# A change to a kernel

A Trainium2 kernel in raw Bass. Each change is traced through the code before it is run; then its result is given, and at the end why.

## The inputs

The reference program's inputs, by name, type and shape:

~~~text
x: float32 [1, 1024, 128]
ctx_1024: float32 [1, 6404, 128]
g_xattn: float32 [1]
g_ffn: float32 [1]
L0_xattn_Wq: float32 [128, 128]
L0_xattn_Wkv: float32 [16, 128]
L0_xattn_Wc: float32 [128, 128]
L0_ffn_rW1: float32 [128, 512]
L0_ffn_rb1: float32 [512]
L0_ffn_rW2: float32 [512, 512]
L0_ffn_rb2: float32 [512]
L0_ffn_rW3: float32 [512, 8]
L0_ffn_rb3: float32 [8]
L0_ffn_eW1: float32 [8, 128, 512]
L0_ffn_eb1: float32 [8, 512]
L0_ffn_eW2: float32 [8, 512, 128]
L0_ffn_eb2: float32 [8, 128]
~~~

## The kernel

This version passes the check below. Parts that the changes do not touch are left out, as marked.

~~~python
from contextlib import ExitStack
import concourse.bass as bass
from concourse import mybir
F32 = mybir.dt.float32
F32R = mybir.dt.float32r
BF16 = mybir.dt.bfloat16
U32 = mybir.dt.uint32
ALU = mybir.AluOpType
ACT = mybir.ActivationFunctionType
AX = mybir.AxisListType
P = 128
D = 128
TOK = 1024
NT = TOK // P
M = 6404
PAIRS = M // 2
NKV = -(-PAIRS // P)
TAIL = PAIRS - (NKV - 1) * P
H, DH = 16, 8
HALF = 512
NL = TOK // HALF
SCALE = 1.0 / (DH ** 0.5)
EPS = 1e-5
HID = 4 * D
KH = HID // P
E, TOPK = 8, 2
CAP = int(TOK / E * 1.25)
SLOTS = E * CAP
NS = SLOTS // P
NG, GH = 4, 4
RS = 32
W = 256
NQ = TOK // W
TQ = W // P
HB = HALF // W
NCH = 8
CH_ENDS = [2 * -(-PAIRS * (c + 1) // (2 * NCH)) for c in range(NCH)]
CHUNKS = [(0 if c == 0 else CH_ENDS[c - 1], CH_ENDS[c]) for c in range(NCH)]
CHUNK = max(e - b for b, e in CHUNKS)
MID = CHUNKS[NCH // 2][0]
NKG = -(-PAIRS // HALF)
LOWEST = -3.0e38
SEARCHED = NT - 2
STEP = CHUNKS[1][1] - CHUNKS[1][0]
LEAD = 5
FAR = 16384.0
def program(nc, x, ctx_mem, g_xattn, g_ffn, Wq, Wkv, Wc, rW1, rb1, rW2, rb2, rW3, rb3, eW1, eb1, eW2, eb2, out):
# ... lines 48 to 51 left out
    with ExitStack() as stack:
        def sb(name, shape, dt=F32):
            return stack.enter_context(nc.sbuf_tensor(name, shape, dt))
        def sem(name):
            return stack.enter_context(nc.semaphore(name))
        ps = stack.enter_context(nc.psum_tensor("ps", [P, 8 * HALF], F32))
        def bank(b, n=1):
            return ps[:, b * HALF:(b + n) * HALF]
# ... lines 60 to 63 left out
        consts = sb("consts", [P, HALF])
        C_WQ, C_WC, C_WKV, C_B, C_ROW = 0, 128, 256, 272, 320
# ... lines 66 to 86 left out
        def sba(name, shape, dt=F32):
            return attention.enter_context(nc.sbuf_tensor(name, shape, dt))
# ... lines 89 to 98 left out
        kd_blk = sba("kd_blk", [P, GH, HALF], F32R)
        q_rows = sba("q_rows", [P, NG, TOK], F32R)
        with ExitStack() as early:
            gain = early.enter_context(nc.sbuf_tensor("gain", [P, 3, CHUNK], F32))
            q_nat = early.enter_context(nc.sbuf_tensor("q_nat", [P, NT, D], F32))
            sel_hi = early.enter_context(nc.sbuf_tensor("sel_hi", [P, H, RS], F32R))
            sel_lo = early.enter_context(nc.sbuf_tensor("sel_lo", [P, H, RS], F32R))
            pick_p = early.enter_context(nc.sbuf_tensor("pick_p", [P, NT, P], BF16))
        k_blk = sba("k_blk", [P, GH, TOK], F32R)
# ... lines 108 to 118 left out
        at = sba("at", [P, 2], U32)
# ... lines 120 to 125 left out
        id_row = sba("id_row", [P, TOK])
# ... lines 127 to 148 left out
        weight_v = sba("weight_v", [P, NT])
        k_a = sba("k_a", [P, 2, P], F32R)
        rr = sba("rr", [P, 1])
        ge = sba("ge", [P, 8])
        k_low = sba("k_low", [P, 1])
        k_sgn = sba("k_sgn", [P, 1])
        k_one = sba("k_one", [P, 1])
        v_ext = sba("v_ext", [P, NT, RS])
        mx = sba("mx", [P, NT, H])
        nm_hi = shared[0:H, 0:TOK]
        nm_lo = shared[0:H, TOK:2 * TOK]
        kd_a = shared[:, 2 * TOK:2 * TOK + HALF]
        chosen = kd_blk[:].bitcast(F32)[:, 0:2, 0:CHUNK]
        m_rows = [nc.dram_tensor(f"m_rows{i}", [P * NCH, CHUNK], F32) for i in range(SEARCHED)]
        kv_flat = kv_nat[:].rearrange("p t two d -> p (t two d)")
        m_all = (kv_flat[:, 0:PAIRS], kv_flat[:, PAIRS:2 * PAIRS])
        probs = [s[:, 0:GH * W].rearrange("p (j l) -> p j l", j=GH)
                 for s in (kv_flat, kv_flat[:, GH * W:], kv_flat[:, 20 * W:], id_row)]
        av = kv_flat[:, 8 * W:16 * W].rearrange("p (a g l) -> p a g l", a=2, g=NG)
        mem = kv_flat[:, 16 * W:16 * W + TOK].rearrange("p (t d) -> p t d", t=NT)
        memT = kv_flat[:, 16 * W + TOK:16 * W + 2 * TOK]
        memT_d = kv_flat[:, 16 * W + 2 * TOK:16 * W + 2 * TOK + HALF]
        rise = kv_flat[:, 16 * W:16 * W + 4 * HALF].rearrange("p (b k) -> p b k", b=4)
        rden = sba("rden", [P, H])
        att = sba("att", [P, D])
        attT = sba("attT", [P, P])
        attention.close()
        routed = sb("routed", [P, NS, D])
        dT = sb("dT", [P, SLOTS])
        hh = sb("hh", [P, 2, KH, CAP])
        eoT = sb("eoT", [P, SLOTS])
        with ExitStack() as hidden:
            h1 = hidden.enter_context(nc.sbuf_tensor("h1", [P, KH, TOK], F32))
            h2 = hidden.enter_context(nc.sbuf_tensor("h2", [P, KH, TOK], F32))
        get = sb("get", [P, NS, TOK], F32R)
        r8 = sb("r8", [P, NT, E])
        m8 = sb("m8", [P, NT, 8])
# ... lines 186 to 220 left out
        xn_rows = nc.dram_tensor("xn_rows", [TOK, D], F32)
# ... lines 222 to 231 left out
        s_qhi = sem("q_hi_ready"); s_qlo = sem("q_lo_ready")
        s_kvT = sem("kv_transposed"); s_khi = sem("kvt_hi_ready"); s_klo = sem("kvt_lo_ready")
        s_sc = sem("scores_ready"); s_scd = sem("score_gains_product"); s_rl = sem("gains_ready"); s_qn = sem("q_nat_ready"); s_pair = [sem("pair0_gathered"), sem("pair1_gathered")]; s_kd = sem("pairs_differenced"); s_qnp = sem("q_nat_product"); s_dots = sem("pair_products_ready"); s_kz = sem("key_blocks_zeroed"); s_scu = sem("scores_used"); s_idx = sem("idx_ready")
        s_diag = sem("diag_ready"); s_row = sem("id_row_product"); s_rowc = sem("id_row_copied")
        s_q4 = sem("q_rows_product"); s_qa = sem("q_rows_ready"); s_cr = sem("best_chunk_ready"); s_mst = [sem(f"m_rows_stored{i}") for i in range(SEARCHED)]; s_ch = [sem("chunk0_gathered"), sem("chunk1_gathered")]; s_own = sem("own_row_ready"); s_at = sem("winning_pair_ready"); s_dot = sem("dot_ready"); s_hits = sem("hits_ready")
        s_first = sem("first_ready"); s_slot = sem("slots_product"); s_pk = sem("picks_ready")
        s_rows = sem("rows_product"); s_count = sem("row_count_ready"); s_idxc = sem("row_list_ready")
        s_mem = [sem(f"mem_gathered{j}") for j in range(4)]
        s_mT = sem("mem_transposed"); s_mTs = sem("memT_copied"); s_mkv = sem("mkv_product")
        s_ka = sem("keys_rounded"); s_kb = sem("mkv_ready"); s_md = sem("memT_differences"); s_kdp = sem("key_differences_product"); s_kda = sem("key_differences_rounded"); s_kdb = sem("key_difference_blocks"); s_p1d = sem("rises_product"); s_p1r = sem("rises_ready")
        s_p1 = sem("logits_for_max_ready"); s_p1u = sem("logits_for_max_used")
        s_nmrow = [sem(f"minus_max_row{L}") for L in range(NQ)]
        s_lg = sem("logits_ready"); s_ex = sem("probs_ready"); s_avd = sem("av_done"); s_avc = sem("av_copied")
        s_avT = sem("av_transposed"); s_att = sem("att_ready"); s_attT = sem("att_transposed"); s_attTs = sem("attT_copied")
        s_wc = sem("projected"); s_x1 = sem("x1_ready")
        s_dve = sem("dve_step"); s_dveb = sem("dve_attention_step"); s_pool = sem("pool_step")
        s_h1 = sem("h1_products"); s_h1s = sem("h1_ready"); s_h2 = sem("h2_products"); s_h2s = sem("h2_ready")
        s_rz = sem("router_columns_zeroed"); s_rp = sem("router_chunk_products"); s_rps = sem("router_chunks_copied"); s_fold = sem("fold_ready")
        s_r = sem("router_logits"); s_m8 = sem("router_sorted"); s_e8 = sem("router_exp")
# ... lines 251 to 259 left out
        KV_PIECE = 5
# ... lines 261 to 264 left out
        def item_of(e, k):
            return KH * e + k + turned_for[e].stop
        def item_of_turn(t):
            e = next(e for e in range(E) if t in turned_for[e])
            return KH * e + t
        combine_at = lambda i: ((0, 1, 2, 7)[i // 2] * HALF + (i % 2) * 2 * D)
        def turned_by(c):
            return 2 * -(-CHUNKS[c][1] // HALF)
        def turns_at(c):
            upto = [4, 6, 8, 10, 11, 13, 2 * NKG, 2 * NKG]
            return range(upto[c - 1], upto[c])
        def max_jobs(T):
            jobs, together = [], 2 if T <= 4 else 1
            for i in range(NT):
                h, mine = 0, []
                while h < H:
                    w = together if i < TQ or i == TQ and len(mine) <= LEAD else 1
                    mine.append((i, (h // GH, h % GH, h % GH + w)))
                    h += w
                if i:
                    mine.insert(1, (i - 1, None))
                jobs += mine
            return jobs + [(NT - 1, None)]
        def opening_of(T):
            return max_turns(T)[0] + LEAD
        def by_rise(T, m):
            return max_jobs(T)[m][1] is not None and m < opening_of(T)
        def places(T, m):
            return 4 if m < opening_of(T) else 3 if T <= 4 else 2
        def job_bank(T, m):
            return m % places(T, m) * (1 if m >= opening_of(T) and T <= 4 else 2)
        def logit_banks(T):
            return (3, 4, 5) if T <= 4 else (4, 5)
        def weighed_at(T, u):
            b = 3 if T == 3 else 2
            return range(u - b, u) if u and u % b == 0 and u <= NQ * NG * T else range(0)
        def rises_before(T, m):
            return sum(by_rise(T, k) for k in range(m))
        def max_turns(T):
            jobs = max_jobs(T)
            return [jobs.index((TQ * (q + 1) - 1, None)) + 1 for q in range(NQ)]
        def jobs_at(T, step):
            first, last = opening_of(T), (NQ - 1) * NG * T - 2
            def upto(x):
                return first + -(-(len(max_jobs(T)) - first) * min(x + 1, last) // last)
            return range(0 if step < 0 else upto(step - 1), upto(step))
        HIDDEN_AT = {0: [(1, 0)], 1: [(1, 1), (1, 2)], 2: [(1, 3)], 4: [(2, 0)], 6: [(2, 1)], 8: [(2, 2)]}
        def by_count(eng, emit):
            with eng.register("rows_" + str(eng.engine).split(".")[-1]) as reg:
                eng.wait_ge(s_count, 1)
                eng.reg_load(reg, n_rows[0:1, 0:1])
                n = eng.snap(reg, min_val=1, max_val=TOK)
                with eng.If(n <= 3 * P):
                    emit(3)
                with eng.Else():
                    with eng.If(n <= 4 * P):
                        emit(4)
                    with eng.Else():
                        emit(NT)
# ... lines 324 to 365 left out
        def _(pool):
            n = [0]
            def link(ins):
                n[0] += 1
                ins.then_inc(s_pool, 1)
                pool.wait_ge(s_pool, n[0])
# ... lines 372 to 417 left out
            def gather_chunk(i):
                b2 = i % 2
                pool.wait_ge(s_cr, i + 1)
                pool.wait_ge(s_mst[i], 16 * NCH)
                pool.indirect_dma_start(out=chosen[:, b2, :], out_offset=None, in_=m_rows[i][:, :],
                                        in_offset=bass.IndirectOffsetOnAxis(ap=chunk_row[:, b2:b2 + 1], axis=0)
                                        ).then_inc(s_ch[b2], 16)
            def gather_pair(i):
                b2 = i % 2
                pool.wait_ge(s_at, i + 1)
                pool.indirect_dma_start(out=pair[:, b2, :], out_offset=None, in_=kv_pairs,
                                        in_offset=bass.IndirectOffsetOnAxis(ap=at[:, b2:b2 + 1], axis=0)
                                        ).then_inc(s_pair[b2], 16)
            def products_of(i):
                b2 = i % 2
                pool.wait_ge(s_pair[b2], 16 * (i // 2 + 1))
                link(pool.tensor_tensor(pair[:, b2, D:], pair[:, b2, D:], pair[:, b2, 0:D], ALU.subtract))
                pool.wait_ge(s_qn, i // 4 + 1)
                pool.tensor_tensor(pair[:, b2, 0:D], pair[:, b2, D:], q_nat[:, i, :], ALU.mult).then_inc(s_dots, 1)
            def index_of(i):
                link(pool.tensor_copy(at_f[:], at[:, i % 2:i % 2 + 1]))
                pool.wait_ge(s_dot, i + 1)
                link(pool.tensor_scalar(odd[:], dot[:, i % 2:i % 2 + 1], 0.0, None, ALU.is_gt))
                link(pool.tensor_scalar(idxf[:, i:i + 1], at_f[:], 2.0, odd[:, 0:1], ALU.mult, ALU.add))
                if i:
                    pool.wait_ge(s_row, i)
                pool.tensor_scalar(diag[:], ident[:], idxf[:, i:i + 1], None, ALU.mult).then_inc(s_diag, 1)
            def own_row(i):
                pool.wait_ge(s_rowc, i + 1)
                if i:
                    pool.wait_ge(s_hits, i)
                pool.tensor_tensor(own[:], id_row[:, i * P:(i + 1) * P], not_earlier[:], ALU.add).then_inc(s_own, 1)
            def first_of(i):
                pool.wait_ge(s_hits, i + 1)
                link(pool.tensor_tensor(hits_a[:, i:i + 1], hits_a[:, i:i + 1], hits_b[:, i:i + 1], ALU.add))
                link(pool.tensor_scalar(first[:, i:i + 1], hits_a[:, i:i + 1], 0.0, None, ALU.is_equal))
                pool.tensor_tensor(seen_f[:, i + 1:i + 2], seen_f[:, i:i + 1], first[:, i:i + 1], ALU.add
                                   ).then_inc(s_first, 1)
                pool.wait_ge(s_first, i + 1)
# ... lines 457 to 468 left out
                else:
                    index_of(i - 1)
                if i >= 2:
                    first_of(i - 2)
                if i == NT - 1:
                    own_row(i - 1)
                if i >= SEARCHED:
                    gather_pair(i)
            first_of(NT - 2)
            pool.memset(kd_blk[:].bitcast(F32), 0.0)
            def gather(T):
                pool.wait_ge(s_idxc, 1)
                for t in range(T):
                    if t >= 4:
                        pool.wait_ge(s_mT, t - 3)
                    pool.indirect_dma_start(out=mem[:, t, :], out_offset=None, in_=kv,
                                            in_offset=bass.IndirectOffsetOnAxis(ap=row_u[:, t:t + 1], axis=0)
                                            ).then_inc(s_mem[t % 4], 16)
                    if t == 2:
                        pool.memset(k_blk[:].bitcast(F32)[:, :, 0:T * P], 0.0).then_inc(s_kz, 1)
            by_count(pool, gather)
            for half in range(NL):
                pool.wait_ge(s_ve, NL + half + 1)
                t = slice(4 * half, 4 * half + 4)
                pool.tensor_tensor(rstd[:, t], var_eps[:, t], minus_half[:, t], ALU.pow).then_inc(s_rstd, 1)
            pool.wait_ge(s_x1, NT)
            link(pool.iota(tok1_i8[:], pattern=[[P, NT]], base=1, channel_multiplier=1))
            link(pool.tensor_copy(tok1[:], tok1_i8[:]))
            for k in range(4):
# ... lines 498 to 514 left out
        def _(act):
# ... lines 516 to 525 left out
            act.wait_ge(s_cT, 1)
            act.copy(consts[:, 0:D], ps[:, 3 * HALF:3 * HALF + D]).then_inc(s_cs, 1)
            def round_kv(jobs):
                for k in jobs:
                    g, part = divmod(k, 2)
                    act.wait_ge(s_kvT, k + 1)
                    cols = slice(g * HALF, min((g + 1) * HALF, PAIRS))
                    act.copy(kvt_hi[part][:, cols], ps[:, (6 + part) * HALF:(6 + part) * HALF + cols.stop - cols.start]
                             ).then_inc(s_khi, 1)
            def copy_turned(half):
                act.wait_ge(s_xT, half + 1)
                act.copy(xnT[:, half * HALF:(half + 1) * HALF], bank(q_bank[half])).then_inc(s_xTs, 1)
            def round_q(half):
                act.wait_ge(s_qp, half + 1)
                act.copy(q_hi[:, half * HALF:(half + 1) * HALF], bank(q_bank[half])).then_inc(s_qhi, 1)
            def copy_q_nat(half):
                act.wait_ge(s_qnp, half + 1)
                act.copy(q_nat[:, 4 * half:4 * half + 4, :], bank(6).rearrange("p (t e) -> p t e", t=4)).then_inc(s_qn, 1)
            round_kv([0])
            copy_turned(0)
# ... lines 546 to 548 left out
            def index_row(i):
                act.wait_ge(s_row, i + 1)
                act.copy(id_row[:, i * P:(i + 1) * P], ps[:, 6 * HALF:6 * HALF + P]).then_inc(s_rowc, 1)
            def side_jobs(i):
                g, half = (i - 1) // NL, (i - 1) % NL
                act.wait_ge(s_q4, i)
                act.copy(q_rows[:, g, half * HALF:(half + 1) * HALF], bank(7)).then_inc(s_qa, 1)
            for i in range(NT):
                for c, (start, end) in enumerate(CHUNKS):
# ... lines 558 to 575 left out
                if i == 0:
                    copy_q_nat(0)
                    act.wait_ge(s_cT, 2)
                    act.copy(consts[:, D:C_ROW + 10], ps[:, 7 * HALF + D:7 * HALF + C_ROW + 10]).then_inc(s_cs, 1)
                    act.wait_ge(s_cs, 2)
                    act.activation(gates[:], consts[:, C_ROW + E:C_ROW + E + 2], ACT.Tanh).then_inc(s_cs, 1)
                    act.wait_ge(s_const, 5)
                    act.copy(wk_rep[:, :, 0:3 * DH].rearrange("p j (r d) -> p j r d", r=3),
# ... lines 584 to 586 left out
                    for r in (0, 2):
                        act.copy(sel_hi[:, :, r * DH:(r + 1) * DH], head_dims).then_inc(s_cs, 1)
                    act.copy(sel_lo[:, :, DH:2 * DH], head_dims).then_inc(s_cs, 1)
            side_jobs(NT)
            index_row(NT - 2)
            index_row(NT - 1)
            def hidden_rows(layer, half, k):
                src, done, to, c = ((s_h1, s_h1s, h1, C_B + E * KH) if layer == 1 else
                                    (s_h2, s_h2s, h2, C_B + E * KH + KH))
                n = KH * half + k
                act.wait_ge(src, n + 1)
                act.activation(to[:, k, half * HALF:(half + 1) * HALF], bank(n % 4), ACT.Relu,
                               bias=consts[:, c + k:c + k + 1]).then_inc(done, 1)
            def attention_act(T):
                for t in range(T + 1):
                    if t < T:
                        act.wait_ge(s_mT, t + 1)
                        act.copy(memT[:, t * P:(t + 1) * P], ps[:, (t % 2) * HALF:(t % 2) * HALF + P]).then_inc(s_mTs, 1)
                    if t:
                        act.wait_ge(s_mkv, t)
                        if t >= 3:
                            act.wait_ge(s_kb, t - 2)
                        b = 2 + (t - 1) % 2
                        act.activation(k_a[:, (t - 1) % 2, :], ps[:, b * HALF:b * HALF + P], ACT.Identity,
                                       scale=k_sgn[:, 0:1], bias=k_one[:, 0:1]).then_inc(s_ka, 1)
                act.wait_ge(s_kdp, 1)
                act.activation(kd_a[:, 0:T * P // 2], ps[:, 0:T * P // 2], ACT.Identity, scale=k_sgn[:, 0:1]
                               ).then_inc(s_kda, 1)
                steps, n = NG * T, 0
                def rise_of(m):
                    if by_rise(T, m):
                        act.wait_ge(s_p1d, rises_before(T, m) + 1)
                        w = (2 if T <= 4 else 1) * T * P // 2
                        b = (job_bank(T, m) + 1) * HALF
                        act.activation(rise[:, m % 4, 0:w], ps[:, b:b + w], ACT.Relu).then_inc(s_p1r, 1)
                for m in jobs_at(T, -1):
                    rise_of(m)
                def copy_av(group):
                    q, g = divmod(group, NG)
                    act.wait_ge(s_avd, (group + 1) * T)
                    if q >= 2:
                        act.wait_ge(s_avT, TQ * (q - 1))
                    act.copy(av[:, q % 2, g, :], ps[:, 6 * HALF:6 * HALF + W]).then_inc(s_avc, 1)
                for period in range(1, NQ + 2):
                    for s in range(steps):
                        if period == NQ + 1 and s - 1 in HIDDEN_AT and s != 3:
                            for layer, k in HIDDEN_AT[s - 1]:
                                hidden_rows(layer, 0, k)
                        if period >= 2 and s >= 3 and (s - 3) % 4 == 0 and (s - 3) // 4 < TQ:
                            act.wait_ge(s_attT, TQ * (period - 2) + (s - 3) // 4 + 1)
                            act.copy(attT[:], ps[:, 7 * HALF:7 * HALF + P]).then_inc(s_attTs, 1)
                        take = jobs_at(T, (period - 1) * steps + s) if period <= NQ else ()
                        if period <= NQ:
                            u = (period - 1) * steps + s
                            if u >= len(probs):
                                act.wait_ge(s_avd, u - len(probs) + 1)
                            for b in range(GH // HB):
                                act.wait_ge(s_lg, n + 1)
                                act.activation(probs[u % len(probs)][:, b * HB:(b + 1) * HB, :], bank(logit_banks(T)[n % len(logit_banks(T))]), ACT.Exp,
                                               scale=SCALE).then_inc(s_ex, 1)
                                n += 1
                                for m in (take[(len(take) + 1) // 2:] if b else take[:(len(take) + 1) // 2]):
                                    rise_of(m)
                        u = (period - 1) * steps + s
                        if u and s % T == 0 and u // T <= NQ * NG:
                            copy_av(u // T - 1)
                        if period == NQ + 1 and s == 0:
                            act.wait_ge(s_xT, NL + 1)
                            act.copy(xnT[:, 0:HALF], bank(4)).then_inc(s_xTs, 1)
                        if period == NQ + 1 and s == 3:
                            for layer, k in HIDDEN_AT[s - 1]:
                                hidden_rows(layer, 0, k)
            by_count(act, attention_act)
            hidden_rows(2, 0, 3)
            act.wait_ge(s_xT, NL + 2)
            act.copy(xnT[:, HALF:], bank(5)).then_inc(s_xTs, 1)
            for k in range(KH):
                hidden_rows(1, 1, k)
# ... lines 665 to 668 left out
            for e in range(E + 2):
                for t in (turned_for[e] if e < E else ()):
                    act.wait_ge(s_dT, t + 1)
                    b = (3 + item_of_turn(t) % 2) * HALF
                    act.copy(dT[:, t * P:(t + 1) * P], ps[:, b:b + P]).then_inc(s_dTs, 1)
                for k in (range(KH) if e < E else ()):
                    if k == 0 and e >= 2:
# ... lines 676 to 678 left out
                    act.activation(hh[:, e % 2, k, :], ps[:, b * HALF:b * HALF + CAP], ACT.Relu,
                                   bias=consts[:, C_B + KH * e + k:C_B + KH * e + k + 1]).then_inc(s_e1s, 1)
                if e >= 2 and e - 2 in groups:
                    act.wait_ge(s_iw, 1)
                    act.wait_ge(s_eT, groups.index(e - 2) + 1)
                    for n, t in enumerate(done_with[e - 2]):
                        act.activation(eo[:, t, 0, :], ps[:, 6 * HALF + n * P:6 * HALF + (n + 1) * P], ACT.Identity,
                                       scale=info[:, 1, t:t + 1]).then_inc(s_eh, 1)
        @block.vector
        def _(dve):
            n = [0]
            def link(ins):
                n[0] += 1
                ins.then_inc(s_dve, 1)
                dve.wait_ge(s_dve, n[0])
            def normalise(src, tiles, phase):
                dve.wait_ge(s_rstd, phase)
                for i in tiles:
                    dve.tensor_scalar(xn[:, i, :], src[:, i, :], mv[:, i, 0:1], rstd[:, i:i + 1],
                                      ALU.subtract, ALU.mult).then_inc(s_xn, 1)
# ... lines 699 to 712 left out
            def kvt_lows(jobs):
                for k in jobs:
                    g, part = divmod(k, 2)
                    dve.wait_ge(s_khi, k + 1)
                    cols = slice(g * HALF, min((g + 1) * HALF, PAIRS))
                    dve.tensor_tensor(kvt_lo[part][:, cols], ps[:, (6 + part) * HALF:(6 + part) * HALF + cols.stop - cols.start],
                                      kvt_hi[part][:, cols], ALU.subtract).then_inc(s_klo, 1)
            def low_q(half):
                dve.wait_ge(s_qhi, half + 1)
                cols = slice(half * HALF, (half + 1) * HALF)
                dve.tensor_tensor(q_lo[:, cols], bank(q_bank[half]), q_hi[:, cols], ALU.subtract).then_inc(s_qlo, 1)
# ... lines 724 to 726 left out
            def dot_of(i):
                dve.wait_ge(s_dots, i + 1)
                dve.tensor_reduce(dot[:, i % 2:i % 2 + 1], pair[:, i % 2, 0:D], AX.X, ALU.add).then_inc(s_dot, 1)
            def hits_of(i):
                if i:
                    dve.wait_ge(s_diag, i + 1)
                    dve.wait_ge(s_rowc, i)
                    dve.wait_ge(s_hits, i)
                    dve.tensor_scalar(junk[:, P:P + i * P], id_row[:, 0:i * P], idxf[:, i:i + 1], 0.0, ALU.is_equal,
                                      ALU.add, accum_out=hits_a[:, i:i + 1])
                dve.wait_ge(s_own, i + 1)
                dve.tensor_scalar(junk[:, 0:P], own[:], idxf[:, i:i + 1], 0.0, ALU.is_equal, ALU.add,
                                  accum_out=hits_b[:, i:i + 1]).then_inc(s_hits, 1)
            def best_of(i, c):
                if i < SEARCHED:
                    return best[:, i % 2, 0, c:c + 1]
                return best[:, i % 2, 1 + c // 4, c % 4:c % 4 + 1]
            def find_in_chunk(i):
                b2 = i % 2
                dve.wait_ge(s_ch[b2], 16 * (i // 2 + 1))
                link(dve.max_index(at8[:, b2, 0, :], best8[:, b2, 0, :], chosen[:, b2, :]))
                dve.scalar_tensor_tensor(out=at[:, b2:b2 + 1], in0=chunk8[:, b2, 0:1], scalar=float(STEP),
                                         in1=at8[:, b2, 0, 0:1], op0=ALU.mult, op1=ALU.add).then_inc(s_at, 1)
# ... lines 750 to 834 left out
            for i in range(NT):
                dve.tensor_scalar(pick_p[:, i, :], iota1[:], slot_p[:, i:i + 1], None, ALU.is_equal).then_inc(s_pk, 1)
            dve.wait_ge(s_rows, 1)
            link(dve.tensor_copy(row_c[:].rearrange("p k t -> p (k t)"), ps[:, 5 * HALF:5 * HALF + 3 * NT]))
            n[0] += 1
# ... lines 840 to 845 left out
            def attention_dve(T):
                n = [0]
                def link(ins):
                    n[0] += 1
                    ins.then_inc(s_dveb, 1)
                    dve.wait_ge(s_dveb, n[0])
                for t in range(T):
                    n[0] += 1
                    if t:
                        dve.wait_ge(s_dveb, n[0] - 1)
                    dve.tensor_scalar(junk[:], id_row[:], row_f[:, t:t + 1], 0.0, ALU.is_equal, ALU.add,
                                      accum_out=uses[:, t:t + 1]).then_inc(s_dveb, 1)
                dve.wait_ge(s_dveb, n[0])
                link(dve.tensor_tensor(weight_v[:, 0:T], uses[:, 0:T], row_c[:, 2, 0:T], ALU.mult))
                dve.wait_ge(s_kz, 1)
                hk = T * P // 2
                for t in range(T):
                    if t == T - 1:
                        dve.wait_ge(s_mTs, T)
                        dve.tensor_tensor(memT_d[:, 0:hk], memT[:, hk:2 * hk], memT[:, 0:hk], ALU.subtract
                                          ).then_inc(s_md, 1)
                    dve.wait_ge(s_ka, t + 1)
                    c, b, bv = slice(t * P, (t + 1) * P), (2 + t % 2) * HALF, (4 + t % 2) * HALF
                    for j in range(GH):
                        r = slice(RS * j, RS * (j + 1))
                        dve.scalar_tensor_tensor(out=k_blk[r, j, c], in0=ps[r, b:b + P], scalar=k_low[r, 0:1],
                                                 in1=k_a[r, t % 2, :].bitcast(F32), op0=ALU.mult, op1=ALU.add)
                    dve.tensor_copy(v_ext[:, t, DH:DH + 1], weight_v[:, t:t + 1])
                    dve.tensor_scalar(v_ext[:, t, 0:DH], ps[:, bv:bv + DH], weight_v[:, t:t + 1], None, ALU.mult
                                      ).then_inc(s_kb, 1)
                dve.wait_ge(s_kdp, 1)
                dve.wait_ge(s_kda, 1)
                for j in range(GH):
                    r = slice(RS * j, RS * (j + 1))
                    last = dve.scalar_tensor_tensor(out=kd_blk[r, j, 0:hk], in0=ps[r, 0:hk], scalar=k_low[r, 0:1],
                                                    in1=kd_a[r, 0:hk].bitcast(F32), op0=ALU.mult, op1=ALU.add)
                last.then_inc(s_kdb, 1)
                jobs, steps = max_jobs(T), NG * T
                hu = 2 if T <= 4 else 1
                def max_job(m):
                    i, unit = jobs[m]
                    dve.wait_ge(s_p1, m + 1)
                    if unit is not None and by_rise(T, m):
                        dve.wait_ge(s_p1r, rises_before(T, m) + 1)
                        g, j0, j1 = unit
                        for j in range(j0, j1):
                            b, k = job_bank(T, m) * HALF + (j - j0) * hk, slice((j - j0) * hk, (j - j0 + 1) * hk)
                            last = dve.tensor_tensor_reduce(out=rise[:, m % 4, k], in0=ps[:, b:b + hk],
                                                            in1=rise[:, m % 4, k], scale=1.0, scalar=LOWEST,
                                                            op0=ALU.add, op1=ALU.max,
# ... lines 896 to 997 left out
            dve.tensor_tensor(pick_a[:], iota1[:, 0:NS].unsqueeze(1).broadcast_to([P, kt, NS]),
                              slot_a[:].unsqueeze(2).broadcast_to([P, kt, NS]), ALU.is_equal).then_inc(s_dve, 1)
            link(dve.scalar_tensor_tensor(out=slot_b[:], in0=slot_a[:], scalar=-float(P), in1=slot1[:],
                                          op0=ALU.mult, op1=ALU.add))
# ... lines 1002 to 1044 left out
            def out_rows(c):
                t, b = slice(2 * c, 2 * c + 2), combine_at(2 * c)
                low = ps[:, b:b + HALF].rearrange("p (t k d) -> p t k d", t=2, k=2)[:, :, 1, :]
                dve.wait_ge(s_acc, c + 1)
                dve.tensor_tensor(fin[:, t, :], low, acc[:, t, :], ALU.add).then_inc(s_fin, 2)
# ... lines 1050 to 1058 left out
        def _(pe):
# ... lines 1060 to 1077 left out
            def turn_x(half):
                pe.wait_ge(s_xn, 4 * (half + 1))
                for t in range(4):
                    last = pe.transpose(ps[:, q_bank[half] * HALF + t * P:q_bank[half] * HALF + (t + 1) * P],
                                        xn[:, 4 * half + t, :], ident[:])
                last.then_inc(s_xT, 1)
            def project_q(half):
                pe.wait_ge(s_xTs, half + 1)
                pe.matmul(bank(q_bank[half]), consts[:, C_WQ:C_WQ + D], xnT[:, half * HALF:(half + 1) * HALF],
                          start=True, stop=True).then_inc(s_qp, 1)
            def project_q_nat(half):
                pe.wait_ge(s_qlo, half + 1)
                for t in range(4):
                    last = pe.matmul(ps[:, 6 * HALF + t * P:6 * HALF + (t + 1) * P],
                                     xnT[:, half * HALF + t * P:half * HALF + (t + 1) * P], consts[:, C_WQ:C_WQ + D],
                                     start=True, stop=True)
                last.then_inc(s_qnp, 1)
# ... lines 1095 to 1103 left out
            def small_operands():
                pe.wait_ge(s_const, 2)
                pe.wait_ge(s_small, 16 * 9)
                pe.wait_ge(s_klo, 2 * NKG)
                pe.transpose(ps[:, b7 + C_WC:b7 + C_WC + D], wc_nat[:], ident[:])
                pe.transpose(ps[:, b7 + C_WKV:b7 + C_WKV + 2 * DH], wkv_nat[:], ident[0:2 * DH, 0:2 * DH])
                nb = E * KH + 2 * KH + E
                pe.transpose(ps[:, b7 + C_B:b7 + C_B + nb], bias_nat[:], ident[0:nb, 0:nb])
                pe.matmul(ps[:, b7 + C_ROW:b7 + C_ROW + 10], ones[0:1, :], row10[:], start=True, stop=True
                          ).then_inc(s_cT, 1)
            def keep_clock(b, n, some):
                for _ in range(n):
                    pe.matmul(bank(b), some[:], some[:].unsqueeze(1).broadcast_to([P, 4, P]), start=True, stop=True)
            def index_row(i):
                pe.wait_ge(s_diag, i + 1)
                if i:
                    pe.wait_ge(s_rowc, i)
                else:
                    pe.wait_ge(s_qn, NL)
                pe.matmul(ps[:, 6 * HALF:6 * HALF + P], ones[:], diag[:], start=True, stop=True).then_inc(s_row, 1)
            def side_jobs(i):
                g, half = (i - 1) // NL, (i - 1) % NL
                heads, cols = slice(GH * g, GH * (g + 1)), slice(half * HALF, (half + 1) * HALF)
                pe.wait_ge(s_cs, 7)
                pe.wait_ge(s_qlo, half + 1)
                if i >= 2:
                    pe.wait_ge(s_qa, i - 1)
                pe.matmul(bank(7), sel_hi[:, heads, :].rearrange("p j r -> p (j r)"), q_hi[:, cols], start=True, stop=False)
                pe.matmul(bank(7), sel_lo[:, heads, :].rearrange("p j r -> p (j r)"), q_lo[:, cols], start=False, stop=True
                          ).then_inc(s_q4, 1)
            for i in range(NT):
                q_h, q_l = q_hi[:, i * P:(i + 1) * P], q_lo[:, i * P:(i + 1) * P]
                for c, (start, end) in enumerate(CHUNKS):
# ... lines 1137 to 1145 left out
                    for part, done in ((1, s_scd), (0, s_sc)):
# ... lines 1147 to 1150 left out
                        pe.matmul(o, q_h, lo, start=False, stop=False)
                        pe.matmul(o, q_l, hi, start=False, stop=True).then_inc(done, 1)
                    if c == 2 and i >= 1:
                        side_jobs(i)
# ... lines 1155 to 1177 left out
            pe.matmul(sl, below_b[:], first[:], start=True, stop=False)
            pe.matmul(sl, all_b[:], seen_f[:], start=False, stop=True).then_inc(s_slot, 1)
            keep_clock(3, 8, all_b)
            for i in range(NT):
                pe.wait_ge(s_pk, i + 1)
                last = pe.matmul(ps[:, 5 * HALF:5 * HALF + 3 * NT], pick_p[:, i, :],
                                 pick_t[:, i].rearrange("p k t -> p (k t)"), start=(i == 0), stop=(i == NT - 1))
            last.then_inc(s_rows, 1)
            keep_clock(3, 10, all_b)
            def hidden_products(layer, half, k):
# ... lines 1188 to 1200 left out
            def turn_xn(half):
                pe.wait_ge(s_xn, NT + 4 * (half + 1))
                for t in range(4):
                    last = pe.transpose(ps[:, (4 + half) * HALF + t * P:(4 + half) * HALF + (t + 1) * P],
                                        xn[:, 4 * half + t, :], ident[:])
                last.then_inc(s_xT, 1)
            def attention_pe(T):
                for t in range(T + 1):
                    if t < T:
                        pe.wait_ge(s_mem[t % 4], 16 * (t // 4 + 1))
                        if t >= 2:
                            pe.wait_ge(s_mTs, t - 1)
                        pe.transpose(ps[:, (t % 2) * HALF:(t % 2) * HALF + P], mem[:, t, :], ident[:]).then_inc(s_mT, 1)
                    if t:
                        k = t - 1
                        pe.wait_ge(s_mTs, t)
                        if k >= 2:
                            pe.wait_ge(s_kb, k - 1)
                        else:
                            pe.wait_ge(s_idxc, 1)
                        b, bv = (2 + k % 2) * HALF, (4 + k % 2) * HALF
                        pe.matmul(ps[:, b:b + P], wk_rep[:].rearrange("p j r -> p (j r)"), memT[:, k * P:(k + 1) * P],
                                  start=True, stop=True)
                        pe.matmul(ps[:, bv:bv + DH], memT[:, k * P:(k + 1) * P], consts[:, C_WKV + DH:C_WKV + 2 * DH],
                                  start=True, stop=True).then_inc(s_mkv, 1)
                        keep_clock(6, 2, all_b)
                hk = T * P // 2
                pe.wait_ge(s_md, 1)
                pe.matmul(ps[:, 0:hk], wk_rep[:].rearrange("p j r -> p (j r)"), memT_d[:, 0:hk], start=True, stop=True
                          ).then_inc(s_kdp, 1)
                keep_clock(6, 7, all_b)
                pe.wait_ge(s_kb, T)
                pe.wait_ge(s_kdb, 1)
                pe.wait_ge(s_qa, NT)
                jobs, steps, n = max_jobs(T), NG * T, 0
                hu = 2 if T <= 4 else 1
                def weigh(u):
                    group, t = divmod(u, T)
                    pe.wait_ge(s_ex, (GH // HB) * (u + 1))
                    if t == 0 and group:
                        pe.wait_ge(s_avc, group)
                    for j in range(GH):
                        last = pe.matmul(ps[RS * j:RS * (j + 1), 6 * HALF:6 * HALF + W], v_ext[:, t, :],
                                         probs[u % len(probs)][:, j, :], start=(t == 0), stop=(t == T - 1),
                                         skip_group_check=True)
                    last.then_inc(s_avd, 1)
                def max_job(m):
# ... lines 1248 to 1332 left out
            def router_chunks(half):
                pe.wait_ge(s_h2s, KH * (half + 1))
                for c in range(KH):
                    last = pe.matmul(ps[RS * c:RS * (c + 1), (4 + half) * HALF:(5 + half) * HALF], rw3_sb[:, c, :],
                                     h2[:, c, half * HALF:(half + 1) * HALF], start=True, stop=True,
                                     skip_group_check=True)
                last.then_inc(s_rp, 1)
            def router_logits(half):
                pe.wait_ge(s_fold, 1)
                for i in range(4 * half, 4 * half + 4):
                    if i % 2 == 0:
                        pe.wait_ge(s_rps, i // 2 + 1)
                    o = (6 + half) * HALF + (i % 4) * E
                    pe.matmul(ps[:, o:o + E], router_parts[:, i * P:(i + 1) * P], fold[:], start=True, stop=True
                              ).then_inc(s_r, 1)
# ... lines 1348 to 1359 left out
            pe.matmul(ps[:, 5 * HALF:5 * HALF + NT * E], ones[:],
                      counts[3][:, 3:3 + NT, :].rearrange("p t e -> p (t e)"), start=False, stop=True).then_inc(s_pos, 1)
            keep_clock(0, 11, iota1_b)
            for i in range(TOPK * NT):
# ... lines 1364 to 1369 left out
            def slot_free(item):
                if item >= 2:
                    before = item - 2
                    e = next(e for e in range(E) if before < KH * (e + 1) + turned_for[e].stop)
                    first = KH * e + turned_for[e].start
                    if before - first < len(turned_for[e]):
                        pe.wait_ge(s_dTs, turned_for[e].start + before - first + 1)
                    else:
                        pe.wait_ge(s_e1s, before - turned_for[e].stop + 1)
            def turn_routed(e):
                for t in turned_for[e]:
                    pe.wait_ge(s_rt[t], 16)
                    slot_free(item_of_turn(t))
                    b = (3 + item_of_turn(t) % 2) * HALF
                    pe.transpose(ps[:, b:b + P], routed[:, t, :], ident[:]).then_inc(s_dT, 1)
            turn_routed(0)
            rows_done = 0
            for e in range(E + 3):
# ... lines 1388 to 1393 left out
                for k in range(KH):
                    if e < E:
# ... lines 1396 to 1398 left out
                        pe.matmul(ps[:, b * HALF:b * HALF + CAP], ew1_sb[:, e, k * P:(k + 1) * P],
                                  dT[:, e * CAP:(e + 1) * CAP], start=True, stop=True).then_inc(s_e1, 1)
                    if 1 <= e <= E:
                        pe.wait_ge(s_e1s, KH * (e - 1) + k + 1)
# ... lines 1403 to 1431 left out
_INS = ['x', 'ctx_1024', 'g_xattn', 'g_ffn', 'L0_xattn_Wq', 'L0_xattn_Wkv', 'L0_xattn_Wc', 'L0_ffn_rW1', 'L0_ffn_rb1',
        'L0_ffn_rW2', 'L0_ffn_rb2', 'L0_ffn_rW3', 'L0_ffn_rb3', 'L0_ffn_eW1', 'L0_ffn_eb1', 'L0_ffn_eW2', 'L0_ffn_eb2']
def kernel(**inputs):
# ... lines 1435 to 1440 left out
    for name in _INS:
        a = _np.ascontiguousarray(inputs[name])
        arrays[f"in_{name}_dram"] = a
        args.append(nc.dram_tensor(f"in_{name}_dram", a.shape, _mybir.dt.from_np(a.dtype), kind="ExternalInput").ap())
    args.append(nc.dram_tensor("out_0_dram", (1, TOK, D), _mybir.dt.float32, kind="ExternalOutput").ap())
# ... lines 1446 to 1449 left out
~~~

## The check

Each version is built for the chip and then run in the instruction-level simulator with its race detector on. The run must end, and the outputs must be finite and agree with the reference within bounds. A version can fail by a data race, a semaphore race, a deadlock, NaN or inf, wrong values, a read of memory that it has not written, or a refusal by the build. The simulator fills memory that was never written with NaN and refuses most reads of bytes that still belong to an earlier tile. The race detector takes semaphore waits and drains, with what follows from them, as order. Queue order serves between TensorE's matmuls and transposes, except in the row-tile case below; on another engine it does not order a compute instruction's write after an earlier compute instruction's read, whatever the distance. It also counts as data races, when nothing orders them, two engines on one PSUM bank and 32-partition quadrant, reads included; two matmuls from different row tiles of one tiling mode into one bank and quadrant; and two Pool instructions in which different Q7 cores both read or both write the same 16 partitions, the cores being counted from each operand's start partition. A wait on an engine's compute instruction covers its earlier compute instructions. Most reads of SBUF or PSUM bytes last written under another tensor's name are refused, padding included.

## Change 1, to the kernel above

~~~diff
--- before.py
+++ after.py
@@ -167,6 +167,8 @@
         av = kv_flat[:, 8 * W:16 * W].rearrange("p (a g l) -> p a g l", a=2, g=NG)
         mem = kv_flat[:, 16 * W:16 * W + TOK].rearrange("p (t d) -> p t d", t=NT)
         memT = kv_flat[:, 16 * W + TOK:16 * W + 2 * TOK]
+        k_dense = kv_flat[:, 0:TOK]
+        kd_dense = kv_flat[:, TOK:TOK + HALF]
         memT_d = kv_flat[:, 16 * W + 2 * TOK:16 * W + 2 * TOK + HALF]
         rise = kv_flat[:, 16 * W:16 * W + 4 * HALF].rearrange("p (b k) -> p b k", b=4)
         rden = sba("rden", [P, H])
@@ -238,7 +240,7 @@
         s_rows = sem("rows_product"); s_count = sem("row_count_ready"); s_idxc = sem("row_list_ready")
         s_mem = [sem(f"mem_gathered{j}") for j in range(4)]
         s_mT = sem("mem_transposed"); s_mTs = sem("memT_copied"); s_mkv = sem("mkv_product")
-        s_ka = sem("keys_rounded"); s_kb = sem("mkv_ready"); s_md = sem("memT_differences"); s_kdp = sem("key_differences_product"); s_kda = sem("key_differences_rounded"); s_kdb = sem("key_difference_blocks"); s_p1d = sem("rises_product"); s_p1r = sem("rises_ready")
+        s_ka = sem("keys_rounded"); s_kb = sem("key_blocks01_ready"); s_kdn = sem("keys_dense"); s_kb_act = sem("key_block2_ready"); s_kb_pool = sem("key_block3_ready"); s_kdd = sem("key_differences_dense"); s_kdb_act = sem("key_difference_block2"); s_kdb_pool = sem("key_difference_block3"); s_vp = sem("values_product"); s_vx = sem("weighted_values_ready"); s_md = sem("memT_differences"); s_kdp = sem("key_differences_product"); s_kda = sem("key_differences_rounded"); s_kdb = sem("key_difference_blocks"); s_p1d = sem("rises_product"); s_p1r = sem("rises_ready")
         s_p1 = sem("logits_for_max_ready"); s_p1u = sem("logits_for_max_used")
         s_nmrow = [sem(f"minus_max_row{L}") for L in range(NQ)]
         s_lg = sem("logits_ready"); s_ex = sem("probs_ready"); s_avd = sem("av_done"); s_avc = sem("av_copied")
@@ -484,8 +486,14 @@
                     pool.indirect_dma_start(out=mem[:, t, :], out_offset=None, in_=kv,
                                             in_offset=bass.IndirectOffsetOnAxis(ap=row_u[:, t:t + 1], axis=0)
                                             ).then_inc(s_mem[t % 4], 16)
-                    if t == 2:
-                        pool.memset(k_blk[:].bitcast(F32)[:, :, 0:T * P], 0.0).then_inc(s_kz, 1)
+                r = slice(3 * RS, 4 * RS)
+                pool.wait_ge(s_kz, 1)
+                for t in range(T):
+                    c = slice(t * P, (t + 1) * P)
+                    pool.wait_ge(s_kdn, t + 1)
+                    pool.tensor_copy(k_blk[r, 3, c], k_dense[r, c]).then_inc(s_kb_pool, 1)
+                pool.wait_ge(s_kdd, 1)
+                pool.tensor_copy(kd_blk[r, 3, 0:T * P // 2], kd_dense[r, 0:T * P // 2]).then_inc(s_kdb_pool, 1)
             by_count(pool, gather)
             for half in range(NL):
                 pool.wait_ge(s_ve, NL + half + 1)
@@ -598,6 +606,15 @@
                 act.activation(to[:, k, half * HALF:(half + 1) * HALF], bank(n % 4), ACT.Relu,
                                bias=consts[:, c + k:c + k + 1]).then_inc(done, 1)
             def attention_act(T):
+                act.wait_ge(s_rows, 1)
+                act.activation(k_blk[:, :, 0:T * P], id_row[:, 0:T * P].unsqueeze(1).broadcast_to([P, GH, T * P]),
+                               ACT.Identity, scale=0.0).then_inc(s_kz, 1)
+                block2 = slice(2 * RS, 3 * RS)
+                def key_block(t):
+                    c = slice(t * P, (t + 1) * P)
+                    act.wait_ge(s_kdn, t + 1)
+                    act.copy(k_blk[block2, 2, c], k_dense[block2, c]).then_inc(s_kb_act, 1)
+                act.wait_ge(s_kz, 1)
                 for t in range(T + 1):
                     if t < T:
                         act.wait_ge(s_mT, t + 1)
@@ -605,13 +622,18 @@
                     if t:
                         act.wait_ge(s_mkv, t)
                         if t >= 3:
-                            act.wait_ge(s_kb, t - 2)
+                            act.wait_ge(s_kdn, t - 2)
                         b = 2 + (t - 1) % 2
                         act.activation(k_a[:, (t - 1) % 2, :], ps[:, b * HALF:b * HALF + P], ACT.Identity,
                                        scale=k_sgn[:, 0:1], bias=k_one[:, 0:1]).then_inc(s_ka, 1)
+                    if t >= 2:
+                        key_block(t - 2)
                 act.wait_ge(s_kdp, 1)
                 act.activation(kd_a[:, 0:T * P // 2], ps[:, 0:T * P // 2], ACT.Identity, scale=k_sgn[:, 0:1]
                                ).then_inc(s_kda, 1)
+                key_block(T - 1)
+                act.wait_ge(s_kdd, 1)
+                act.copy(kd_blk[block2, 2, 0:T * P // 2], kd_dense[block2, 0:T * P // 2]).then_inc(s_kdb_act, 1)
                 steps, n = NG * T, 0
                 def rise_of(m):
                     if by_rise(T, m):
@@ -865,20 +887,26 @@
                         dve.tensor_tensor(memT_d[:, 0:hk], memT[:, hk:2 * hk], memT[:, 0:hk], ALU.subtract
                                           ).then_inc(s_md, 1)
                     dve.wait_ge(s_ka, t + 1)
-                    c, b, bv = slice(t * P, (t + 1) * P), (2 + t % 2) * HALF, (4 + t % 2) * HALF
-                    for j in range(GH):
+                    c, b = slice(t * P, (t + 1) * P), (2 + t % 2) * HALF
+                    dve.scalar_tensor_tensor(out=k_dense[:, c], in0=ps[:, b:b + P], scalar=k_low[:, 0:1],
+                                             in1=k_a[:, t % 2, :].bitcast(F32), op0=ALU.mult, op1=ALU.add
+                                             ).then_inc(s_kdn, 1)
+                    dve.wait_ge(s_kdn, t + 1)
+                    for j in range(2):
                         r = slice(RS * j, RS * (j + 1))
-                        dve.scalar_tensor_tensor(out=k_blk[r, j, c], in0=ps[r, b:b + P], scalar=k_low[r, 0:1],
-                                                 in1=k_a[r, t % 2, :].bitcast(F32), op0=ALU.mult, op1=ALU.add)
-                    dve.tensor_copy(v_ext[:, t, DH:DH + 1], weight_v[:, t:t + 1])
-                    dve.tensor_scalar(v_ext[:, t, 0:DH], ps[:, bv:bv + DH], weight_v[:, t:t + 1], None, ALU.mult
-                                      ).then_inc(s_kb, 1)
-                dve.wait_ge(s_kdp, 1)
+                        last = dve.tensor_copy(k_blk[r, j, c], k_dense[r, c])
+                    last.then_inc(s_kb, 1)
+                dve.wait_ge(s_vp, 1)
+                dve.tensor_copy(v_ext[:, 0:T, DH], weight_v[:, 0:T])
+                dve.tensor_tensor(v_ext[:, 0:T, 0:DH], ps[:, 4 * HALF:4 * HALF + T * DH].rearrange("p (t d) -> p t d", t=T),
+                                  weight_v[:, 0:T].unsqueeze(2).broadcast_to([P, T, DH]), ALU.mult).then_inc(s_vx, 1)
                 dve.wait_ge(s_kda, 1)
-                for j in range(GH):
+                dve.scalar_tensor_tensor(out=kd_dense[:, 0:hk], in0=ps[:, 0:hk], scalar=k_low[:, 0:1],
+                                         in1=kd_a[:, 0:hk].bitcast(F32), op0=ALU.mult, op1=ALU.add).then_inc(s_kdd, 1)
+                dve.wait_ge(s_kdd, 1)
+                for j in range(2):
                     r = slice(RS * j, RS * (j + 1))
-                    last = dve.scalar_tensor_tensor(out=kd_blk[r, j, 0:hk], in0=ps[r, 0:hk], scalar=k_low[r, 0:1],
-                                                    in1=kd_a[r, 0:hk].bitcast(F32), op0=ALU.mult, op1=ALU.add)
+                    last = dve.tensor_copy(kd_blk[r, j, 0:hk], kd_dense[r, 0:hk])
                 last.then_inc(s_kdb, 1)
                 jobs, steps = max_jobs(T), NG * T
                 hu = 2 if T <= 4 else 1
@@ -1215,22 +1243,28 @@
                         k = t - 1
                         pe.wait_ge(s_mTs, t)
                         if k >= 2:
-                            pe.wait_ge(s_kb, k - 1)
+                            pe.wait_ge(s_kdn, k - 1)
                         else:
                             pe.wait_ge(s_idxc, 1)
-                        b, bv = (2 + k % 2) * HALF, (4 + k % 2) * HALF
+                        b = (2 + k % 2) * HALF
                         pe.matmul(ps[:, b:b + P], wk_rep[:].rearrange("p j r -> p (j r)"), memT[:, k * P:(k + 1) * P],
-                                  start=True, stop=True)
-                        pe.matmul(ps[:, bv:bv + DH], memT[:, k * P:(k + 1) * P], consts[:, C_WKV + DH:C_WKV + 2 * DH],
                                   start=True, stop=True).then_inc(s_mkv, 1)
                         keep_clock(6, 2, all_b)
+                for k in range(T):
+                    bv = 4 * HALF + k * DH
+                    last = pe.matmul(ps[:, bv:bv + DH], memT[:, k * P:(k + 1) * P], consts[:, C_WKV + DH:C_WKV + 2 * DH],
+                                     start=True, stop=True)
+                last.then_inc(s_vp, 1)
                 hk = T * P // 2
                 pe.wait_ge(s_md, 1)
                 pe.matmul(ps[:, 0:hk], wk_rep[:].rearrange("p j r -> p (j r)"), memT_d[:, 0:hk], start=True, stop=True
                           ).then_inc(s_kdp, 1)
                 keep_clock(6, 7, all_b)
-                pe.wait_ge(s_kb, T)
-                pe.wait_ge(s_kdb, 1)
+                for ready in (s_kb, s_kb_act, s_kb_pool):
+                    pe.wait_ge(ready, T)
+                for ready in (s_kdb, s_kdb_act, s_kdb_pool):
+                    pe.wait_ge(ready, 1)
+                pe.wait_ge(s_vx, 1)
                 pe.wait_ge(s_qa, NT)
                 jobs, steps, n = max_jobs(T), NG * T, 0
                 hu = 2 if T <= 4 else 1
~~~

### Trace

1. The hunks, in order.
- Names: `k_dense` = `kv_flat[:, 0:1024]`, `kd_dense` = `kv_flat[:, 1024:1536]`.
- Semaphores: `s_kdn`, `s_kb_act`, `s_kb_pool`, `s_kdd`, `s_kdb_act`, `s_kdb_pool`, `s_vp`, `s_vx` are added; `s_kb` and `s_kdb` now cover blocks 0 and 1.
- Pool: the `k_blk` memset with its `s_kz` increment goes; copies of block 3 (partitions 96 to 127) into `k_blk` and `kd_blk` come in.
- Act: zeroes `k_blk` by scale 0.0 on `id_row`, increments `s_kz`; `key_block` copies block 2.
- Vector: dense key sums, blocks 0 and 1 copied, values weighted once for all tiles, then the differences.
- PE: value products move to bank 4 after the loop; the closing waits are extended.

2. Space and aliasing of the dense names. `kv_flat` must reach 16*256+2*1024+512 = 6656 words for `memT_d`, so 1536 fits. `mem` begins at 4096, so no overlap with `mem`, `memT` or `memT_d`. The same words are `m_all[0]`, `probs[0]` and the first half of `probs[1]`. Could an old reader of `m_all[0]` still be active? The first dense write follows `dve.wait_ge(s_ka, t + 1)`, which follows `s_mkv`, `s_mTs`, `s_mT`, `s_mem` and the pool's wait on `s_idxc`. Pool waited on every `s_mst[i]` before its chunk gathers, and the row list needs the indices of all tiles. Old reads are finished. Can `probs` overwrite early? Exp follows `s_lg`, and PE reaches the logits only after all three key-block counts and all three difference counts. That closes it.

3. The act zeroing. `k_blk` takes the space of `gain`, `q_nat`, the selectors and `pick_p`. The last PE read of `pick_p` is the product that raises `s_rows`, for which act waits first. Earlier readers lie behind the index chain that fed `slot_p`. `id_row` is filled by act itself; its last copy raised `s_rowc`, used by `own_row`, hits and then the slots, so `s_rows` carries that order. The values are finite indices, so 0.0 times them is 0. Output columns 0 to T*128 are those PE uses. Vector, pool and act each wait for `s_kz` before writing `k_blk`.

4. Deadlock and counts with T=3. Act t=0 copies mT 1. At t=1 it copies mT 2, takes mkv 1 and raises ka 1. At t=2 it copies mT 3, takes mkv 2, raises ka 2, then `key_block(0)` needs kdn 1, which vector raises from ka 1. At t=3 it waits kdn 1, raises ka 3, and `key_block(1)` needs kdn 2, from ka 2. PE for k=2 waits kdn 1. Vector at t=2 waits mTs 3, raised at act t=2. Then `s_vp`, `s_md`, `s_kdp`, `s_kda`, `s_kdd` follow in one direction. For T=8 the pool's gather loop waits only for `s_mT` t-3, and pool reaches key copies after it; nothing in the gathers waits for those copies. Counts reach T on each of three semaphores. No cycle.

5. PSUM. Banks 2 and 3: act reads tile t, then vector after `s_ka`, then PE rewrites two tiles later after kdn k-1, covering both. `k_a` slot reuse waits kdn t-2, the reader of tile t-3. Bank 4: T products of 8 columns, at most 64, each with `start=True`. By the Trainium skill on PSUM, a `first_mm` matmul clears bits and not data, so the packed single-product columns survive. Vector reads after `s_vp`; PE proceeds after `s_vx`. One PSUM input only in the values multiply. Bank 0: dropping vector's wait on `s_kdp` is covered, since act waited it before raising `s_kda`.

6. Operands. The pool copies SBUF to SBUF, no PSUM. Slices start at 64 and 96, quadrant boundaries. `v_ext[:, 0:T, DH]` and `weight_v[:, 0:T]` are both [128, T]. Legal as printed.

7. What did the removed memset carry? In the old code pool ran `pool.memset(kd_blk[:].bitcast(F32), 0.0)` with no increment, and the later `pool.memset(k_blk...)` raised `s_kz`. Vector's `s_kz` wait thereby covered the earlier `kd_blk` memset as well. Now `s_kz` comes from act, which says nothing about pool. Question: what orders the `kd_blk` memset before the writes into `kd_blk`?

8. Pool's own copy first: `pool.tensor_copy(kd_blk[r, 3, 0:T * P // 2], ...)` with r = 96 to 128. The memset covers 128 partitions, so cores 6 and 7 write partitions 96 to 127. The copy starts at partition 96; counted from the operand's start, cores 0 and 1 write those partitions. Different cores write the same bytes. The Trainium skill on GPSIMD says consecutive Pool instructions are no barrier between the cores and that a wait on the producer's completion semaphore is needed. The memset has no `then_inc` and no `link`. Pool's waits in between are `s_count`, `s_idxc`, `s_mT`, `s_kz`, `s_kdn`, `s_kdd`; none is raised by a Pool compute instruction after the memset. `s_kb_pool` is raised by later pool copies, but pool never waits for it.

9. Vector and act: vector writes `kd_blk[r, j, 0:hk]` for j = 0, 1 after `s_kdd`, act writes block 2 after `s_kdd`. Both chains go back through `s_ka` and `s_mT` to `s_mem`, the completion of DMAs issued from pool after the memset. Does a DMA completion prove the memset complete? The memset is an engine instruction and the DMA's semaphore is raised by the DMA engines; the skill pages give issue order on the queue, with no statement that a DMA issue waits for an earlier Pool compute instruction. The semaphore chain therefore contains no completion of the memset. PE's wait on `s_kb_pool` comes after, too late for these writes. If the memset landed late it would zero the differences.

10. Weighing. Keys, values, PSUM banks and waits close. The remaining fault is the `kd_blk` memset, whose completion no writer of `kd_blk` now waits for: it races with pool's block 3 copy across Q7 cores, and with the vector and act copies. It holds for every T. The one doubt is whether the DMA issued behind the memset counts as ordering. The forecast is a data race on `kd_blk`.

Verdict before the run: it fails with a data race (chance of passing: 27 in 100).

### Result

The version failed with a data race.

~~~text
RaceCondition: Serialization hazard (Pool instruction with Q7 core 6 reading SBUF partitions 96-111 then Pool instruction with Q7 core 0 reading SBUF partitions 96-111): the earlier instruction completes at semaphore $163 >= 16 and engine Pool has only waited for $163 >= 0 when the current instruction issues; two Q7 cores both reading, or both writing, the same 16 SBUF partitions at the same time can corrupt data and hang the Pool engine (seen on trn2 hardware). Make the Pool engine wait for the earlier instruction's completion before it issues the current one.
Earlier instruction:
I-571 :  PL DMACopy out=[dt.float32@kv_nat_set+4352:[[6656, 128], [1, 128]]] in=[dt.float32@in_ctx_1024_dram_set:[[128, 6404], [1, 128]], dt.uint32@row_u_set+2:[[8, 128], [1, 1]], R[Pool_last_index_569]] queue=qPoolDynamic mode=Copy oob_is_err=True cce_op=AluOpType.bypass single_packet=False ant_dge_precooked=False  update:S[mem_gathered2]+=16
Current instruction:
I-574 :  PL TensorCopy wait:S[keys_dense]>=1 out=[dt.float32r@k_blk_set+396288:[[4096, 32], [1, 128]]] in=[dt.float32@kv_nat_set+638976:[[6656, 32], [1, 128]]]  update:S[key_block3_ready]++1
~~~

## Trying a fix

The message pairs two Pool instructions. I-571 is the gather of tile 2, `mem_gathered2` += 16: its offset read of `row_u` on partitions 96-111 belongs to core 6. I-574 is the first block 3 copy: `k_dense[r, c]` starts at partition 96, so core 0 reads 96-111. Its wait for `s_kdn` 1 leads back to `s_mT` 1 and 2, so to gathers 0 and 1, never to gather 2; hence semaphore 163 is known only as 0. The new copies set this off. Pool must wait for every gather first, with T=8 for two per semaphore. Step 8 names the same slip for the unreported `kd_blk` memset, and step 9 its vector and act side. Removing the `k_blk` memset took its completion out of `s_kz`. Letting the `kd_blk` memset raise `s_kz` too, with all three engines waiting for 2, supplies it before any block write.

~~~diff
--- before.py
+++ after.py
@@ -478,5 +478,5 @@
                     gather_pair(i)
             first_of(NT - 2)
-            pool.memset(kd_blk[:].bitcast(F32), 0.0)
+            pool.memset(kd_blk[:].bitcast(F32), 0.0).then_inc(s_kz, 1)
             def gather(T):
                 pool.wait_ge(s_idxc, 1)
@@ -488,5 +488,7 @@
                                             ).then_inc(s_mem[t % 4], 16)
                 r = slice(3 * RS, 4 * RS)
-                pool.wait_ge(s_kz, 1)
+                for j in range(min(T, 4)):
+                    pool.wait_ge(s_mem[j], 16 * ((T - 1 - j) // 4 + 1))
+                pool.wait_ge(s_kz, 2)
                 for t in range(T):
                     c = slice(t * P, (t + 1) * P)
@@ -615,5 +617,5 @@
                     act.wait_ge(s_kdn, t + 1)
                     act.copy(k_blk[block2, 2, c], k_dense[block2, c]).then_inc(s_kb_act, 1)
-                act.wait_ge(s_kz, 1)
+                act.wait_ge(s_kz, 2)
                 for t in range(T + 1):
                     if t < T:
@@ -880,5 +882,5 @@
                 dve.wait_ge(s_dveb, n[0])
                 link(dve.tensor_tensor(weight_v[:, 0:T], uses[:, 0:T], row_c[:, 2, 0:T], ALU.mult))
-                dve.wait_ge(s_kz, 1)
+                dve.wait_ge(s_kz, 2)
                 hk = T * P // 2
                 for t in range(T):
~~~

With T=3 pool waits for 16 on three semaphores, with T=4 for 16 on four, with T=8 for 32 on four: exactly what its gathers raise, and none of them needs the copies. `s_kz` reaches 2, one from act's zeroing and one from the memset, both free of these waits. The later `rstd` instructions are likely ordered behind the copies through PE and `s_ve`. Remaining risk is a left-out user of `s_kz` or a further hidden fault in the new operands. Chance of passing: 77 in 100.

The patched version passed the check.

The run bears out the missing wait for the gather of tile 2. It does not show that the `kd_blk` memset raced, as no run tested the `s_kz` hunks alone, and the patched version was not run on a chip. The patch cures the reported fault: pool's block 3 copies stay, but the first can no longer overlap gathers still in flight. Act's first `memT` copy now also waits for the memset. That `rstd` is ordered through left-out lines remains a guess.

## Why change 1 failed

The rule that decides the case comes from the check and its message: two Q7 cores that both read the same 16 partitions need a Pool wait or an explicit Pool drain between their instructions, whatever bytes they read.

Before the change, the Pool compute beside these gathers was the `kd_blk` memset in front of them and the `k_blk` memset after the gather at t=2. Both start at partition 0 and read no tensor, so no second core read those partitions. A chip can be harmed too: the hazard is real on trn2. No chip run is shown.

The trace in hindsight. The class was right by another pair. Step 8 decided it, with the `kd_blk` memset against the copy at partition 96; the rule fits the message, the pair does not.

Step 10 is false: "The remaining fault is the `kd_blk` memset". The gather at t=2 against the first `k_blk` copy is a further fault. Its forecast of "a data race on `kd_blk`" is not what the run reports either: neither named instruction touches `kd_blk`. Step 8 set the memset only against the `kd_blk` copy; the check counts partitions, not bytes, so if the memset is unordered, its core 6 already meets core 0 of the first `k_blk` copy, both writing partitions 96 to 111. Step 6 checked the Pool slices only for legality and never set them against the gathers' index reads.

The memset fault is possible but not shown: the checker stopped at I-574 and named the gather. The patched version does not have it, since the memset raises `s_kz` and vector, act and pool wait for 2 before they write `kd_blk`. The doubt in steps 9 and 10, whether a DMA issued behind the memset orders it, stays open.

To carry over. When Pool instructions that touch the same partitions start their operands at different partitions, recount the cores from each operand's start, gather index reads included. Where different cores both read or both write the same 16 partitions, require a Pool wait or an explicit Pool drain between the two that implies the earlier one has completed.
